# A change to a kernel

A Trainium2 kernel in raw Bass. Each change is traced through the code before it is run; then its result is given, and at the end why.

## The inputs

From the reference program:

~~~python
kernel_name = 'mk_xattn_ffn_d1_seqx_r4_665f51'
~~~

The reference program's inputs, by name, type and shape:

~~~text
x: float32 [16, 256, 256]
ctx_1024: float32 [16, 256, 256]
L0_xattn_Wq: float32 [256, 256]
L0_xattn_bq: float32 [256]
L0_xattn_Wk: float32 [256, 256]
L0_xattn_bk: float32 [256]
L0_xattn_Wv: float32 [256, 256]
L0_xattn_bv: float32 [256]
L0_ffn_Wg: float32 [256, 8]
L0_ffn_W1: float32 [8, 256, 1024]
L0_ffn_b1: float32 [8, 1024]
L0_ffn_W2: float32 [8, 1024, 256]
L0_ffn_b2: float32 [8, 256]
~~~

## The kernel

This version passes the check below. Parts that the changes do not touch are left out, as marked.

~~~python
import math
from contextlib import ExitStack
import numpy as np
import concourse.bass as bass
from concourse import mybir
F32 = mybir.dt.float32
F16 = mybir.dt.float16
BF16 = mybir.dt.bfloat16
I32 = mybir.dt.int32
ALU = mybir.AluOpType
ACT = mybir.ActivationFunctionType
AX = mybir.AxisListType
P = 128
def build(nc, x_d, ctx_d, wq_d, bq_d, wk_d, bk_d, wv_d, bv_d, wg_d, w1_d, b1_d, w2_d, b2_d, out_d):
    B, S, D = x_d.shape
    E, _, FF = w1_d.shape
    N = B * S
    K = max(N * 2 // E, 1)
    NT = N // P
    TP = 4
    NP = NT // TP
    PAIR = TP * P
    DC = D // P
    FC = FF // P
    KT = K // P
    SC = S // P
    EPS = 1e-5
    XS = 4.0
    AS = 16.0
    QS = XS * AS
    PS = 4096.0
    LIFT = PS * QS
    FS = 256.0
    SCORE = 1.0 / (XS * QS * math.sqrt(D))
    HI_ROUNDS, LO_ROUNDS = 8, 7
    LO_BITS = 2 * LO_ROUNDS
    STEP = [float(4 ** (HI_ROUNDS - 1 - r)) for r in range(HI_ROUNDS)] + [4.0 ** -(r + 1) for r in range(LO_ROUNDS)]
    ROUNDS = len(STEP)
    HOTS = 4
    KEEP = 5
    EARLY = 4
    ST_X1 = 4
    NOWHERE = float(N)
    LAST = B * S // P // 4 - 2
    with ExitStack() as stack:
        def sb(name, shape, dt=F32):
            return stack.enter_context(nc.sbuf_tensor(name, shape, dt))
        def sem(name):
            return stack.enter_context(nc.semaphore(name))
        rows_d = nc.dram_tensor("rows_d", [N, D + E], F32).ap()
# ... lines 51 to 97 left out
        HT = NT // 2
# ... lines 99 to 105 left out
        c128 = sb("c128", [P, 1], BF16)
        passed = sb("passed", [P, 4])
        gain = sb("gain", [P, ROUNDS + 2, 4])
        apart12 = sb("apart12", [P, ROUNDS, 2])
        upto3 = sb("upto3", [P, ROUNDS])
        thr3 = sb("thr3", [P, 2])
        t12i = sb("t12i", [P, 2], I32); tshl = sb("tshl", [P, 1], I32); kthi = sb("kthi", [P, 1], I32)
        cnt = sb("cnt", [P, 3], BF16)
        kth_q = sb("kth_q", [P, E])
        above = sb("above", [P, 2, NT, E], BF16)
        tot = sb("tot", [P, 2, 2], BF16)
        place = sb("place", [P, 2, NT, E])
        pos = sb("pos", [P, NT, E], I32)
        loi = sb("loi", [P, NT, E], I32); hii = sb("hii", [P, NT, E], I32)
        lo_e = sb("lo_e", [P, NT, 2], BF16)
        hi_e = sb("hi_e", [P, NT])
        oneh = sb("oneh", [P, NT, P], BF16)
        inhi = sb("inhi", [P, NT, KT])
        val = sb("val", [P, NT, 2, KT], BF16)
        idp = sb("idp", [P, 2, KT])
        ids = sb("ids", [P, KT], I32)
        ids_s = sb("ids_s", [P, KT], I32)
        ex = sb("ex", [P, KT, D + E])
        ge = sb("ge", [P, KT])
        ex16 = ex[:].bitcast(F16)
        exT = sb("exT", [P, 2 * DC, K], F16)
        w1r = sb("w1r", [P, DC, FF]); w2r = sb("w2r", [P, FC, D])
        w1 = [sb(f"w1{i}", [P, DC, FF], F16) for i in "hl"]
        w2 = [sb(f"w2{i}", [P, FC, D], F16) for i in "hl"]
        b1e = sb("b1e", [P, FC])
        b2e = sb("b2e", [P, D])
        g32 = sb("g32", [P, 2, PAIR])
        hid = [xres[:, i * NT // 2:(i + 1) * NT // 2, :].bitcast(F16).rearrange("p t d -> p (t d)")
               .rearrange("p (f k) -> p f k", f=FC) for i in range(2)]
        yt = sb("yt", [P, 2, D])
        yo = sb("yo", [P, KT, D])
        w_raw = ex[:].rearrange("p t d -> p (t d)")[:, 0:3 * DC * D].rearrange("p (w c d) -> p w c d", w=3, c=DC)
        prep = [yo[:].rearrange("p t d -> p (t d)")[:, i * DC * D:(i + 1) * DC * D] for i in range(3)]
        wqc = prep[0].rearrange("p (c d) -> p c d", c=DC)
        wqcT, wkT = ([b.bitcast(F16)[:, i * DC * D:(i + 1) * DC * D].rearrange("p (c d) -> p c d", c=DC) for i in range(2)]
                     for b in prep[1:])
        ident16 = sb("ident16", [P, P], F16)
        x1T = [g32, prob[:].rearrange("p (a b) k -> p a (b k)", a=2)]
        x2T = yo[:].rearrange("p t d -> p (t d)").bitcast(F16)[:, 0:4 * PAIR].rearrange("p (c k) -> p c k", c=4)
        bank = [stack.enter_context(nc.psum_tensor(f"bank{i}", [P, 2, 512], F32)) for i in range(4)]
        A_, B_, C_, D_ = bank
        rowT16 = [a.bitcast(F16)[:, 0:4 * P] for a in (C_[:, 0, :], C_[:, 1, :], D_[:, 1, :], C_[:, 0, :])]
        names = """ld_x0 ld_x1 ld_wqk ld_wv ld_wg ld_b ld_bv ld_b2 ld_c0 ld_c1 ld_half const0 const1 const2 const3 and_s same_s
            w_hi_s w_lo_s b_tr b_col wqk_tr wq_sum_s bq_s wq_off_s wqc_s wqc_hi wqc_lo wk_hi wk_lo
            m_mm m_hi m_lo u_mm ub_s wgc_s
            ln1_st var_s rstd_s ln1_mr ln1_nmr xn_rdy xbv wg_hi_s wg_lo_s
            x_tr x_hi x_lo c_tr c_hi c_lo g_mm g_hi g_lo v_mm v_hi v_lo
            s_mm s_max s_nb s_exp s_ri p_tr p_hi p_lo o_mm o_ev
            ln2_st late_st late_var late_rstd ln2_nmr xn2_pool xn2_rdy row_hi row_lo row_t st_x1 st_xn
            x2_tr x2_ev l_mm l_ev
            gate_r st_gate key_tr key_ev srch_c kint_s khi_s klo_s krel_s thr_s thr3_s srch_cmp srch_act srch_mm t12i_s tshl_s kth_s half_s
            kq_s kq_mm above_s tot_s pref_mm pos_a pos_s split_i early_s
            lo_s hot_s hie_s hi_s val_s id_mm id_ev ids_s_ idss_s gat_a gat_b gat_0 gat_1 gat_2 gat_3 ge_s ident16_s ex_tr ex0_act ex0_dve ext_a ext_b
            ld_w1 ld_w2 w1_hi_s w1_lo_s w2_hi_s w2_lo_s b1e_s b2e_s
            h_mm h_hi h_lo y_mm y_t y_o sc_done tick_g tick_s""".split()
        s = {n: sem(n) for n in names}
        block = stack.enter_context(nc.Block())
        def phase_a(body):
            for n in range(NP + 2):
                body(n, n)
        def runs(n, k, shift):
            return 0 <= k - shift < NP
        LD_X, LD_C = (s["ld_x0"], s["ld_x1"]), (s["ld_c0"], s["ld_c1"])
        def landed(n):
            return 16 * (n // 2 + 1)
        def half(a, h):
            return a[:, :, h * 2 * P:(h + 1) * 2 * P]
        def by_half(b, h):
            return b[:, h, :].rearrange("p (c k) -> p c k", c=2)
        def tiles(n):
            return bass.ds(n * TP, TP)
        @block.sync
        def _(sp):
            xv = x_d.rearrange("b (c p) d -> p (b c) d", p=P)
            cv = ctx_d.rearrange("b (c p) d -> p (b c) d", p=P)
            ov = out_d.rearrange("b (c p) d -> p (b c) d", p=P)
            rv = rows_d.rearrange("(t p) d -> p t d", p=P)
            for i, w_d in enumerate((wq_d, wk_d)):
                sp.dma_start(w_raw[:, i], w_d.rearrange("(c p) e -> p c e", p=P)).then_inc(s["ld_wqk"], 16)
            sp.dma_start(ctx[:, 0, 0:2], cv[:, 0:2, :]).then_inc(s["ld_half"], 16)
            sp.dma_start(ctx[:, 0, 2:TP], cv[:, 2:TP, :]).then_inc(LD_C[0], 16)
            for i in range(2):
                if i:
                    sp.wait_ge(LD_C[0], landed(0))
                    sp.dma_start(ctx[:, 1], cv[:, TP:2 * TP, :]).then_inc(LD_C[1], 16)
                sp.dma_start(xres[:, i * TP:(i + 1) * TP, :], xv[:, i * TP:(i + 1) * TP, :]).then_inc(LD_X[i], 16)
            sp.dma_start(bv_bc[:], bv_d.partition_broadcast(P)).then_inc(s["ld_bv"], 16)
            def body(n, k):
                if n + 2 < NP:
                    sp.wait_ge(s["c_tr"], n + 2)
                    sp.dma_start(ctx[:, n % 2], cv[:, tiles(n + 2), :]).then_inc(LD_C[n % 2], 16)
# ... lines 202 to 223 left out
            def rows_T(e, first):
                for h, (gat, ext) in enumerate((("gat_a", "ext_a"), ("gat_b", "ext_b"))):
                    if first and h == 0:
                        continue
                    sp.wait_ge(s[gat], 8 * KT * (e + h))
                    if not first:
                        sp.wait_ge(s["h_mm"], 2 * FC * (e - 1) + FC * (h + 1))
                    for t in range(h * KT // 2, (h + 1) * KT // 2):
                        sp.dma_start_transpose(exT[:, :, t * P:(t + 1) * P], ex16[:, t, 0:2 * D]).then_inc(s[ext], 16)
            def next_w1(e):
                sp.wait_ge(s["w1_lo_s"], 4 * e)
                sp.dma_start(w1r[:, :, :], w1_d[e].rearrange("(c p) f -> p c f", p=P)).then_inc(s["ld_w1"], 16)
            rows_T(0, True)
            next_w1(1)
            for e in range(1, E):
# ... lines 239 to 241 left out
                if e + 1 < E:
                    next_w1(e + 1)
            sp.wait_ge(s["sc_done"], 16 * KT * E)
            sp.wait_ge(s["st_x1"], 16 * ST_X1)
            sp.wait_ge(s["st_xn"], 16 * NP)
            sp.wait_ge(s["st_gate"], 16)
        @block.gpsimd
        def _(pool):
# ... lines 250 to 269 left out
            pool.memset(lift[:], math.log(LIFT)).then_inc(s["const2"], 1)
            def pairs_of(a, h=None):
                v4 = a[:].rearrange("p (a b) -> p a b", a=2)
                return v4 if h is None else v4[:, h:h + 1]
            def scales(i, first, second):
# ... lines 275 to 281 left out
                pool.tensor_scalar(rstd12[:, which].rearrange("p w (a b) -> p (w a) b", a=2),
                                   st12[:, which].rearrange("p w a k -> p (w a) k")[:, :, 2:6:3],
                                   1.0 / (D * XS * XS), EPS / (XS * XS), ALU.mult, ALU.add).then_inc(s["var_s"], 1)
                pool.wait_ge(s["var_s"], i + 1)
                pool.tensor_tensor(rstd12[:, which], rstd12[:, which], mhalf[:, which], ALU.pow).then_inc(s["rstd_s"], 1)
                pool.wait_ge(s["rstd_s"], i + 1)
                if first:
                    pool.tensor_tensor(pairs_of(nmr1), st1[:, :, 1:6:3], rstd1.rearrange("p (a b) -> p a b", a=2), ALU.mult).then_inc(s["ln1_mr"], 1)
                    pool.wait_ge(s["ln1_mr"], i + 1)
                    pool.tensor_scalar(nmr1[:], nmr1[:], -1.0, XS, ALU.mult, ALU.add).then_inc(s["ln1_nmr"], 1)
            def late_rstd(m):
                i = m - LAST
                pool.wait_ge(s["late_st"], 2 * (i + 1))
                pool.tensor_scalar(pairs_of(rstd2L[:, i]), st2L[:, i, :, 2:6:3], 1.0 / (D * XS * XS), EPS / (XS * XS), ALU.mult, ALU.add).then_inc(s["late_var"], 1)
                pool.wait_ge(s["late_var"], i + 1)
                pool.tensor_tensor(rstd2L[:, i], rstd2L[:, i], mhalf[:, 0], ALU.pow).then_inc(s["late_rstd"], 1)
            def add_bv(n):
                pool.wait_ge(s["xn_rdy"], TP * (n + 1))
                pool.tensor_tensor(xres[:, tiles(n), :], xres[:, tiles(n), :], bv_bc[:].unsqueeze(1).broadcast_to([P, TP, D]), ALU.add).then_inc(s["xbv"], 1)
            def split_rows(m):
                if m >= 1:
# ... lines 303 to 315 left out
            def normed_rows(m):
                for t in range(TP):
                    pool.tensor_scalar(xn2[:, m % 2, t], xres[:, m * TP + t], st2[:, t // 2, 1 + 3 * (t % 2):2 + 3 * (t % 2)], rstd2[:, t:t + 1],
                                       ALU.subtract, ALU.mult).then_inc(s["xn2_pool"], 1)
                pool.wait_ge(s["xn2_pool"], TP * (m + 1))
                split_rows(m)
# ... lines 322 to 329 left out
            for r in range(ROUNDS):
                pool.memset(gain[:, r + r // HI_ROUNDS, 0:3], STEP[r])
                pool.memset(apart12[:, r, 0:1], STEP[r])
                pool.memset(apart12[:, r, 1:2], 2.0 * STEP[r])
                pool.memset(upto3[:, r:r + 1], 3.0 * STEP[r] - 0.5 * STEP[HI_ROUNDS - 1 if r < HI_ROUNDS else ROUNDS - 1])
            pool.memset(gain[:, 0:HI_ROUNDS + 2:HI_ROUNDS + 1, 3:4], 0.0)
            pool.memset(c128[:], 128.0).then_inc(s["srch_c"], 1)
            def body(n, k):
                if 1 <= n < NP:
                    scales(n + 1, n + 1 < NP, n >= 2)
                if runs(n, k, 2) and n - 2 < LAST:
                    normed_rows(n - 2)
                if runs(n, k, -1):
                    add_bv(n + 1)
                if n == NP:
                    late_rstd(LAST)
                    late_rstd(LAST + 1)
                if n == NP + 1:
                    pool.wait_ge(s["xn2_rdy"], TP)
                    split_rows(LAST)
                    pool.wait_ge(s["xn2_rdy"], 2 * TP)
                    split_rows(LAST + 1)
            phase_a(body)
            rows_out = out_d.rearrange("b s d -> (b s) d")
            def gather(e, first, second=False):
                pool.wait_ge(s["ids_s_"], e + 1)
                if second:
                    pool.wait_ge(s["ex_tr"], KT // 2)
                    pool.wait_ge(s["ext_b"], 8 * KT)
                elif not first:
                    pool.wait_ge(s["ext_a"], 8 * KT * (e - 1))
                    pool.wait_ge(s["ext_b"], 8 * KT * e)
                if not first:
                    pool.wait_ge(s["ge_s"], e)
                    if not second:
                        pool.wait_ge(s["tick_g"], e - 1)
                    pool.tensor_tensor(pool_tick[:, 0:1], eps[:, 0:1], eps[:, 0:1], ALU.add).then_inc(s["tick_g"], 1)
                for t in range(KT):
                    pool.indirect_dma_start(out=ex[:, t, :], out_offset=None, in_=rows_d,
                                            in_offset=bass.IndirectOffsetOnAxis(ap=ids[:, t:t + 1], axis=0)
                                            ).then_inc(s["gat_b" if t >= KT // 2 else f"gat_{t}" if first else "gat_a"], 16)
            def scatter(e, first, last=False):
                if not first:
                    pool.wait_ge(s["sc_done"], 16 * KT * e)
                for t in range(KT):
                    pool.wait_ge(s["y_o"], KT * e + t + 1)
                    if not (first or last):
                        pool.wait_ge(s["tick_s"], KT * (e - 1) + t + 1)
                    if not last:
                        pool.tensor_tensor(pool_tick[:, t + 1:t + 2], eps[:, 0:1], eps[:, 0:1], ALU.add).then_inc(s["tick_s"], 1)
                    pool.indirect_dma_start(out=rows_out, out_offset=bass.IndirectOffsetOnAxis(ap=ids_s[:, t:t + 1], axis=0),
                                            in_=yo[:, t, :], in_offset=None, compute_op=ALU.add).then_inc(s["sc_done"], 16)
            pool.wait_ge(s["st_xn"], 16 * NP)
            pool.wait_ge(s["st_gate"], 16)
            gather(0, True)
            pool.wait_ge(s["st_x1"], 16 * ST_X1)
            gather(1, False, True)
            scatter(0, True)
            with pool.Fori(1, E - 1) as e:
                gather(e + 1, False)
                scatter(e, False)
            scatter(E - 1, False, True)
        @block.scalar
        def _(act):
            def hi(dst, src, mm, done, count, scale=1.0, bias=0.0, func=ACT.Identity):
                act.wait_ge(s[mm], count)
                act.activation(dst, src, func, bias=bias, scale=scale).then_inc(s[done], 1)
            def apply_ln1(n):
                act.wait_ge(s["ln1_nmr"], n + 1)
                if n:
                    act.wait_ge(s["x_tr"], n)
                for t in range(TP):
                    act.activation(xn[:, t, :], xres[:, n * TP + t], ACT.Identity,
                                   bias=nmr1[:, t:t + 1], scale=rstd1[:, t:t + 1]).then_inc(s["xn_rdy"], 1)
            def apply_ln2(m, t0=0, t1=TP):
                act.wait_ge(s["ln2_nmr"], m - LAST + 1)
                act.wait_ge(s["row_lo"], TP * (m - 1))
                for t in range(t0, t1):
                    act.activation(xn2[:, m % 2, t], xres[:, m * TP + t], ACT.Identity,
                                   bias=nmr2L[:, m - LAST, t:t + 1], scale=rstd2L[:, m - LAST, t:t + 1]).then_inc(s["xn2_rdy"], 1)
            def x1_evict(m):
                for h in range(2):
                    act.wait_ge(s["x2_tr"], 2 * (m - LAST) + h + 1)
                    act.activation(half(x1T[m - LAST], h), by_half(C_, h), ACT.Copy).then_inc(s["x2_ev"], 1)
            def evict_v(n):
                if n < NP - 1:
                    act.wait_ge(s["v_mm"], n + 1)
                    act.activation(v[0][:, n % 2], D_[:].rearrange("p a (b d) -> p (a b) d", d=D), ACT.Identity).then_inc(s["v_hi"], 1)
                else:
                    for h in range(2):
                        act.wait_ge(s["v_mm"], n + 1 + h)
                        act.activation(v[0][:, n % 2, 2 * h:2 * h + 2], D_[:, h, :].rearrange("p (b d) -> p b d", d=D), ACT.Identity).then_inc(s["v_hi"], 1)
            def w1_hi(e, c):
                act.activation(w1[0][:, c], w1r[:, c], ACT.Copy, scale=FS).then_inc(s["w1_hi_s"], 1)
            act.dma_start(brow[NB1:NB1 + DC, :], bq_d.rearrange("(f p) -> f p", p=P)).then_inc(s["ld_b"], 16)
            act.dma_start(brow[NB1 + DC:NB1 + 2 * DC, :], bk_d.rearrange("(f p) -> f p", p=P)).then_inc(s["ld_b"], 16)
# ... lines 426 to 428 left out
            act.wait_ge(s["b_tr"], 1)
            act.activation(bcol[:], A_[:, 1, 0:NB1 + 2 * DC], ACT.Copy).then_inc(s["b_col"], 1)
            hi(wkT[0].rearrange("p c d -> p (c d)"), B_[:, 1, :], "wqk_tr", "wk_hi", 2, scale=AS)
            hi(wqcT[0], wqc, "wqc_s", "wqc_hi", DC)
# ... lines 433 to 438 left out
            def body(n, k):
# ... lines 440 to 447 left out
                if k == 0:
                    act.wait_ge(s["ld_wg"], 16)
                    act.activation(wg16[:, :, 0:E], wg[:], ACT.Copy, scale=AS).then_inc(s["wg_hi_s"], 1)
                    act.wait_ge(s["const2"], 5)
                if n == NP - 1:
# ... lines 453 to 471 left out
                if runs(n, k, 0):
# ... lines 473 to 475 left out
                    for h in range(2):
                        act.wait_ge(s["s_max"], 2 * n + h + 1)
                        act.activation(nbias[:, 2 * h:2 * h + 2], nmax[:, 2 * h:2 * h + 2], ACT.Identity, bias=lift[:], scale=SCORE).then_inc(s["s_nb"], 1)
                        act.wait_ge(s["s_nb"], 2 * n + h + 1)
                        for t in range(2 * h, 2 * h + 2):
                            act.activation(prob[:, t, :], D_[:, t // 2, (t % 2) * S:(t % 2 + 1) * S], ACT.Exp,
                                           bias=nbias[:, t:t + 1], scale=SCORE,
                                           accum_out=rsum[:, t:t + 1]).then_inc(s["s_exp"], 1)
            phase_a(body)
            act.wait_ge(s["key_tr"], 1)
            act.activation(B_[:, 1, 0:2 * P], A_[:, 0, 0:2 * P], ACT.Sigmoid, scale=1.0 / (XS * AS)).then_inc(s["key_ev"], 1)
            act.activation(keyT[:], A_[:, 0, 0:2 * P].rearrange("p (a b) -> p a b", a=2), ACT.Sigmoid, scale=1.0 / (XS * AS)).then_inc(s["key_ev"], 1)
            act.wait_ge(s["l_ev"], NP)
            act.activation(gate[:], logit[:], ACT.Sigmoid, scale=1.0 / (XS * AS)).then_inc(s["gate_r"], 1)
            for r in range(ROUNDS):
                if r:
# ... lines 492 to 495 left out
                act.activation(thr3[:, r % 2:r % 2 + 1], gain[:, b, 3:4], ACT.Identity, bias=upto3[:, r:r + 1]).then_inc(s["thr3_s"], 1)
                if r == 0:
                    act.wait_ge(s["khi_s"], 1)
                if r == HI_ROUNDS:
                    act.wait_ge(s["krel_s"], 1)
                act.wait_ge(s["thr3_s"], r + 1)
                with nc.allow_low_precision(reason="sums of 256 signs are whole numbers of at most 256"):
                    act.activation(asign[:], khi[:] if r < HI_ROUNDS else krel[:], ACT.Sign, bias=thr3[:, r % 2:r % 2 + 1], scale=-1.0,
                                   accum_out=cnt[:, 2:3]).then_inc(s["srch_act"], 1)
                if 2 <= r < 2 + TP:
                    apply_ln2(LAST + 1, r - 2, r - 1)
                if r == 1:
                    act.wait_ge(s["kint_s"], 2)
                    act.activation(klo[:], C_[:, 1, 0:2 * P].bitcast(I32).rearrange("p (a b) -> p a b", a=2), ACT.Copy,
                                   scale=1.0 / (1 << LO_BITS)).then_inc(s["klo_s"], 1)
            act.activation(act_tick[:], eps[:, 0:1], ACT.Gelu)
            def layer1(e, first):
                act.wait_ge(s["b1e_s"], e + 1)
                for u in range(2 * FC):
                    h, f = u // FC, u % FC
                    act.wait_ge(s["h_mm"], 2 * FC * e + u + 1)
                    src = bank[(u % 4) // 2][:, u % 2, :]
                    if not (first and u < 2):
                        act.wait_ge(s["h_lo"], 2 * FC * e + u - 1)
                    act.activation(g32[:, u % 2, :], src, ACT.Gelu, bias=b1e[:, f:f + 1],
                                   scale=1.0 / (XS * FS))
                    if not first and f == 0:
                        act.wait_ge(s["y_mm"], KT * (e - 1) + (KT // 2) * (h + 1))
                    act.activation(hid[0][:, f, h * 512:(h + 1) * 512], src, ACT.Gelu, bias=b1e[:, f:f + 1],
                                   scale=1.0 / (XS * FS)).then_inc(s["h_hi"], 1)
            def layer2(e, first, last):
                act.wait_ge(s["ge_s"], e + 1)
                if not first:
                    act.wait_ge(s["sc_done"], 16 * KT * e)
                if not last:
                    act.wait_ge(s["ld_w1"], 16 * (e + 2))
                for t in range(KT):
                    if not last and t < DC:
                        w1_hi(e + 1, t)
                    act.wait_ge(s["y_t"], KT * e + t + 1)
                    act.activation(yo[:, t, :], yt[:, t % 2, :], ACT.Copy, scale=ge[:, t:t + 1]).then_inc(s["y_o"], 1)
            for t in range(0, KT // 2, 2):
                act.wait_ge(s["ex_tr"], t + 1)
                act.activation(exT[:, :, t * P:(t + 1) * P], rowT16[t].rearrange("p (c k) -> p c k", c=4), ACT.Copy).then_inc(s["ex0_act"], 1)
            act.wait_ge(s["st_x1"], 16 * ST_X1)
            layer1(0, True)
            layer2(0, True, False)
            with act.Fori(1, E - 1) as e:
                layer1(e, False)
                layer2(e, False, False)
            layer1(E - 1, False)
            layer2(E - 1, False, True)
        @block.vector
        def _(dve):
            def stats(n, st, a, h):
                dve.bn_stats(st[:, h, :], xres[:, n * TP + 2 * h:n * TP + 2 * h + 2, :].rearrange("p t d -> p d t")).then_inc(s[a + "_st"], 1)
            def lo(dst, src, hi_, ready, count, done, scale=None):
                dve.wait_ge(s[ready], count)
                if scale is None:
                    dve.tensor_tensor(dst, src, hi_, ALU.subtract).then_inc(s[done], 1)
                else:
                    dve.scalar_tensor_tensor(dst, src, scale, hi_, ALU.mult, ALU.subtract).then_inc(s[done], 1)
            def w1_lo(e, j):
                c, cols = j // 2, slice((j % 2) * (FF // 2), (j % 2 + 1) * (FF // 2))
                dve.wait_ge(s["w1_hi_s"], DC * e + c + 1)
                dve.scalar_tensor_tensor(w1[1][:, c, cols], w1r[:, c, cols], FS, w1[0][:, c, cols],
                                         ALU.mult, ALU.subtract).then_inc(s["w1_lo_s"], 1)
            def search_constants():
                dve.wait_ge(s["const2"], 1)
                dve.tensor_scalar(apart[:], apart[:], E - 1, None, ALU.bitwise_and).then_inc(s["and_s"], 1)
                dve.wait_ge(s["and_s"], 1)
                dve.tensor_scalar(same16[:], apart[:], 0.0, None, ALU.is_equal).then_inc(s["same_s"], 1)
                dve.wait_ge(s["same_s"], 1)
                dve.wait_ge(s["const1"], 6)
                dve.tensor_tensor(order16[:, 0], same16[:], before16[:], ALU.mult).then_inc(s["early_s"], 1)
                dve.tensor_copy(order16[:, 1:4], same16[:, :].unsqueeze(1).broadcast_to([P, 3, P])).then_inc(s["early_s"], 1)
                dve.tensor_scalar(half16[:], same16[:], -0.5, None, ALU.mult).then_inc(s["half_s"], 1)
            search_constants()
            dve.wait_ge(s["wqk_tr"], 1)
            dve.tensor_reduce(wq_sum[:], B_[:, 0, :].rearrange("p (c d) -> p c d", c=DC), AX.X, ALU.add).then_inc(s["wq_sum_s"], 1)
            dve.wait_ge(s["b_col"], 1)
            dve.tensor_scalar(bq256[:], bcol[:, NB1:NB1 + DC], 1.0 / D, None, ALU.mult).then_inc(s["bq_s"], 1)
            dve.wait_ge(s["wq_sum_s"], 1)
            dve.wait_ge(s["bq_s"], 1)
            dve.scalar_tensor_tensor(wq_off[:], wq_sum[:], -1.0 / D, bq256[:], ALU.mult, ALU.add).then_inc(s["wq_off_s"], 1)
            dve.wait_ge(s["wq_off_s"], 1)
            for c in range(DC):
                dve.tensor_scalar(wqc[:, c, :], B_[:, 0, c * D:(c + 1) * D], wq_off[:, c:c + 1], AS, ALU.add, ALU.mult).then_inc(s["wqc_s"], 1)
            lo(wkT[1].rearrange("p c d -> p (c d)"), B_[:, 1, :], wkT[0].rearrange("p c d -> p (c d)"), "wk_hi", 1, "wk_lo", AS)
            dve.wait_ge(s["wqc_s"], DC)
# ... lines 586 to 593 left out
            def small_results():
                dve.wait_ge(s["u_mm"], 1)
                dve.tensor_scalar(ub[:], B_[:, 0, 0:DC], XS, None, ALU.mult).then_inc(s["ub_s"], 1)
                dve.wait_ge(s["ub_s"], 1)
            def body(n, k):
                def next_stats():
                    dve.wait_ge(s["ln1_nmr"], n + 1)
                    dve.wait_ge(LD_X[(n + 1) % 2], landed(n + 1))
                    for h in range(2):
                        stats(n + 1, st1, "ln1", h)
                def low_v():
                    if n < NP - 1:
                        lo(v[1][:, n % 2], D_[:].rearrange("p a (b d) -> p (a b) d", d=D), v[0][:, n % 2], "v_hi", n + 1, "v_lo")
                    else:
                        for h in range(2):
                            lo(v[1][:, n % 2, 2 * h:2 * h + 2], D_[:, h, :].rearrange("p (b d) -> p b d", d=D),
                               v[0][:, n % 2, 2 * h:2 * h + 2], "v_hi", n + 1 + h, "v_lo")
                def x1_stats(h):
                    m = n - 1
                    if m < LAST:
                        if h == 0 and n >= 2:
                            dve.wait_ge(s["xn2_pool"], TP * (n - 1))
                        st, name = st2, "ln2_st"
                    else:
                        st, name = st2L[:, m - LAST], "late_st"
                    dve.wait_ge(s["o_ev"], TP * m + 2 * h + 2)
                    dve.bn_stats(st[:, h, :], xres[:, m * TP + 2 * h:m * TP + 2 * h + 2, :].rearrange("p t d -> p d t")).then_inc(s[name], 1)
                def late_scale(m):
                    i = m - LAST
                    dve.wait_ge(s["late_rstd"], i + 1)
                    r2, n2 = (a.rearrange("p (a b) -> p a b", a=2) for a in (rstd2L[:, i], nmr2L[:, i]))
                    dve.wait_ge(s["late_rstd"], i + 1)
                    dve.scalar_tensor_tensor(n2, st2L[:, i, :, 1:6:3], -1.0, r2, ALU.mult, ALU.mult).then_inc(s["ln2_nmr"], 1)
                def late_logit(m):
                    i = m - LAST
                    src = (D_[:, 1, 0:TP * E], B_[:, 0, 0:TP * E])[i]
                    dve.wait_ge(s["l_mm"], NP - i)
                    dve.scalar_tensor_tensor(logit[:, tiles(m), :], src.rearrange("p (t e) -> p t e", e=E), AS,
                                             rstd2L[:, i].unsqueeze(2).broadcast_to([P, TP, E]), ALU.mult, ALU.mult).then_inc(s["l_ev"], 1)
                def add_attended(t):
                    if t % 2 == 0:
                        dve.wait_ge(s["o_mm"], TP * (n - 1) + t + 2)
                    xt = xres[:, (n - 1) * TP + t]
                    dve.scalar_tensor_tensor(xt, A_[:, t // 2, (t % 2) * D:(t % 2 + 1) * D], rinv[:, t:t + 1], xt,
                                             ALU.mult, ALU.add).then_inc(s["o_ev"], 1)
                def row_max():
                    for h in range(2):
                        dve.wait_ge(s["s_mm"], 2 * n + h + 1)
                        if n:
                            dve.wait_ge(s["s_nb"], 2 * n)
                        dve.tensor_reduce(nmax[:, 2 * h:2 * h + 2], D_[:, h, :].rearrange("p (b k) -> p b k", k=S), AX.X, ALU.max, negate=True).then_inc(s["s_max"], 1)
# ... lines 645 to 651 left out
                if runs(n, k, 0):
                    for c in range(DC):
                        dve.wait_ge(s["g_hi"], DC * n + c + 1)
                        dve.scalar_tensor_tensor(gT[1][:, c, :], A_[:, c, :], ub[:, c:c + 1], gT[0][:, c, :],
                                                 ALU.add, ALU.subtract).then_inc(s["g_lo"], 1)
                if n == NP - 1:
                    low_v()
# ... lines 659 to 681 left out
                if 0 <= n - 3 < LAST:
                    src = D_ if n == NP else C_
                    dve.wait_ge(s["l_mm"], n - 2)
                    dve.tensor_reduce(logit[:, tiles(n - 3), :], src[:, 0, 0:2 * TP * E].rearrange("p (t a e) -> p t e a", a=2, e=E),
                                      AX.X, ALU.add).then_inc(s["l_ev"], 1)
                if n == NP - 1:
                    dve.wait_ge(s["u_mm"], 2)
                    dve.scalar_tensor_tensor(wgc[:], C_[:, 1, 0:E].unsqueeze(1).broadcast_to([P, DC, E]), -1.0 / D, wg[:],
                                             ALU.mult, ALU.add).then_inc(s["wgc_s"], 1)
                if runs(n, k, 0) and n < NP - 1:
                    row_max()
# ... lines 693 to 704 left out
            def w1_lo_piece(i):
                c, cols = i // 4, slice((i % 4) * (FF // 4), (i % 4 + 1) * (FF // 4))
                if i == 0:
                    dve.wait_ge(s["w1_hi_s"], DC)
                w = dve.scalar_tensor_tensor(w1[1][:, c, cols], w1r[:, c, cols], FS, w1[0][:, c, cols], ALU.mult, ALU.subtract)
                if i % 2:
                    w.then_inc(s["w1_lo_s"], 1)
            def search_round(keys, r):
# ... lines 713 to 716 left out
                if r == 0:
                    dve.tensor_scalar(kint[1], kb, (1 << LO_BITS) - 1, None, ALU.bitwise_and).then_inc(s["kint_s"], 1)
                elif 3 <= r < 3 + 8 // 2 or HI_ROUNDS <= r < HI_ROUNDS + 8 // 2:
                    w1_lo_piece(r - 3 if r < HI_ROUNDS else r - HI_ROUNDS + 8 // 2)
                elif r == ROUNDS - 3:
                    dve.tensor_copy(t12i[:, 0:1], gain[:, HI_ROUNDS, 3:4]).then_inc(s["t12i_s"], 1)
                elif r == ROUNDS - 2:
                    dve.wait_ge(s["t12i_s"], 1)
                    dve.tensor_scalar(tshl[:], t12i[:, 0:1], LO_BITS, None, ALU.logical_shift_left).then_inc(s["tshl_s"], 1)
                dve.wait_ge(s["srch_mm"], r + 1)
                dve.scalar_tensor_tensor(passed[:], A_[:, 1, 0:4], float(K), gain[:, b, :], ALU.is_ge, ALU.mult,
# ... lines 728 to 730 left out
            dve.wait_ge(s["key_ev"], 1)
            dve.tensor_scalar(kint[0], kb, LO_BITS, None, ALU.logical_shift_right).then_inc(s["kint_s"], 1)
            dve.wait_ge(s["kint_s"], 1)
            dve.tensor_copy(khi[:], kint[0].rearrange("p (a b) -> p a b", a=2)).then_inc(s["khi_s"], 1)
# ... lines 735 to 737 left out
            dve.wait_ge(s["klo_s"], 1)
            dve.scalar_tensor_tensor(krel[:], khi[:], gain[:, HI_ROUNDS, 3:4], klo[:], ALU.subtract, ALU.add).then_inc(s["krel_s"], 1)
            dve.wait_ge(s["krel_s"], 1)
            for r in range(HI_ROUNDS, ROUNDS):
                search_round(krel, r)
            dve.tensor_scalar(t12i[:, 1:2], gain[:, ROUNDS + 1, 3:4], float(1 << LO_BITS), None, ALU.mult).then_inc(s["t12i_s"], 1)
            dve.wait_ge(s["t12i_s"], 2)
            dve.wait_ge(s["tshl_s"], 1)
            dve.tensor_tensor(kthi[:], tshl[:], t12i[:, 1:2], ALU.bitwise_or).then_inc(s["kth_s"], 1)
            dve.wait_ge(s["kth_s"], 1)
            kth = kthi[:].bitcast(F32)
            dve.tensor_scalar(kth_q[:], pick[:], kth, None, ALU.mult).then_inc(s["kq_s"], 1)
            dve.wait_ge(s["key_ev"], 2)
            for a, op in enumerate((ALU.is_gt, ALU.is_equal)):
# ... lines 752 to 759 left out
            def split_places(c, e0, e1):
                dve.scalar_tensor_tensor(place[:, :, :, e0:e1].rearrange("p a t e -> p (a t) e"),
                                         B_[:, 0, :].rearrange("p (x e) -> p x e", e=E)[:, :, e0:e1], NOWHERE,
                                         above[:, :, :, e0:e1].rearrange("p a t e -> p (a t) e"),
                                         ALU.subtract, ALU.mult).then_inc(s["pos_a"], 1)
                dve.wait_ge(s["pos_a"], c)
                dve.scalar_tensor_tensor(pos[:, :, e0:e1], place[:, 0, :, e0:e1], NOWHERE, place[:, 1, :, e0:e1],
                                         ALU.add, ALU.add).then_inc(s["pos_s"], 1)
                dve.wait_ge(s["pos_s"], c)
                dve.tensor_scalar(loi[:, :, e0:e1], pos[:, :, e0:e1], P - 1, None, ALU.bitwise_and).then_inc(s["split_i"], 1)
                dve.tensor_scalar(hii[:, :, e0:e1], pos[:, :, e0:e1], int(math.log2(P)), None,
                                  ALU.logical_shift_right).then_inc(s["split_i"], 1)
# ... lines 772 to 774 left out
            def places(e, first):
                if not first:
                    dve.wait_ge(s["id_mm"], e)
                dve.tensor_copy(lo_e[:], loi[:, :, bass.ds(e, 1)].broadcast_to([P, NT, 2])).then_inc(s["lo_s"], 1)
                dve.tensor_copy(hi_e[:], hii[:, :, bass.ds(e, 1)].rearrange("p t o -> p (t o)")).then_inc(s["hie_s"], 1)
                dve.wait_ge(s["hie_s"], e + 1)
                dve.tensor_tensor(inhi[:], iota8[:], hi_e[:, :].unsqueeze(2).broadcast_to([P, NT, KT]), ALU.is_equal).then_inc(s["hi_s"], 1)
                dve.wait_ge(s["hi_s"], e + 1)
                dve.tensor_tensor(val[:, :, 0, :], inhi[:], tileno[:], ALU.mult).then_inc(s["val_s"], 1)
                dve.tensor_scalar(val[:, :, 1, :], inhi[:], partno[:, 0:1], None, ALU.mult).then_inc(s["val_s"], 1)
                dve.wait_ge(s["lo_s"], e + 1)
            def onehot(j):
                part = slice(NT // HOTS * j, NT // HOTS * (j + 1))
                dve.tensor_tensor(oneh[:, part].rearrange("p t (k o) -> p t k o", o=2),
                                  iota16[:].rearrange("p (k o) -> p k o", o=2).unsqueeze(1).broadcast_to([P, NT // HOTS, P // 2, 2]),
                                  lo_e[:, part].unsqueeze(2).broadcast_to([P, NT // HOTS, P // 2, 2]),
                                  ALU.is_equal).then_inc(s["hot_s"], 1)
            def read_list(e, first, from_=D_):
                dve.wait_ge(s["id_mm"], e + 1)
                if not first:
                    dve.wait_ge(s["ids_s_"], e)
                dve.tensor_copy(idp[:], from_[:, 0, 0:2 * KT].rearrange("p (a t) -> p a t", a=2)).then_inc(s["id_ev"], 1)
            def ids_of(e, first):
                dve.wait_ge(s["id_ev"], e + 1)
                if not first:
                    dve.wait_ge(s["idss_s"], e)
                dve.scalar_tensor_tensor(ids[:], idp[:, 0, :], float(P), idp[:, 1, :], ALU.mult, ALU.add).then_inc(s["ids_s_"], 1)
            def keep(e, first):
                if first:
                    for t in range(KT // 2):
                        dve.wait_ge(s[f"gat_{t}"], 16)
                else:
                    dve.wait_ge(s["gat_a"], 8 * KT * e)
                dve.wait_ge(s["gat_b"], 8 * KT * (e + 1))
                if not first:
                    dve.wait_ge(s["y_o"], KT * e)
                    dve.wait_ge(s["sc_done"], 16 * KT * e)
                dve.tensor_copy(ids_s[:], ids[:]).then_inc(s["idss_s"], 1)
                dve.tensor_copy(ge[:], ex[:, :, bass.ds(D + e, 1)].rearrange("p t o -> p (t o)")).then_inc(s["ge_s"], 1)
                dve.tensor_copy(b2e[:], b2_bc[:, bass.ds(e, 1), :].rearrange("p o d -> p (o d)")).then_inc(s["b2e_s"], 1)
            def b1_of(e, first):
                if not first:
                    dve.wait_ge(s["h_hi"], 2 * FC * e)
                dve.tensor_copy(b1e[:], bcol[:, bass.ds(e * FC, FC)]).then_inc(s["b1e_s"], 1)
            def w2_split(e, j, first):
                rows = slice(j * (FC // 4), (j + 1) * (FC // 4))
                if j == 0:
                    dve.wait_ge(s["ld_w2"], 16 * (e + 1))
                    if not first:
                        dve.wait_ge(s["y_mm"], KT * e)
                dve.tensor_scalar(w2[0][:, rows], w2r[:, rows], FS, None, ALU.mult).then_inc(s["w2_hi_s"], 1)
                dve.wait_ge(s["w2_hi_s"], 4 * e + j + 1)
                dve.scalar_tensor_tensor(w2[1][:, rows], w2r[:, rows], FS, w2[0][:, rows],
                                         ALU.mult, ALU.subtract).then_inc(s["w2_lo_s"], 1)
            def expert(e, first, next1, next2):
                b1_of(e, first)
                if not first and next1:
                    read_list(e + 1, False, D_)
                for u in range(2 * FC):
                    h, f = u // FC, u % FC
                    dve.wait_ge(s["h_hi"], 2 * FC * e + u + 1)
                    dve.tensor_tensor(hid[1][:, f, h * 512:(h + 1) * 512], g32[:, u % 2, :], hid[0][:, f, h * 512:(h + 1) * 512],
                                      ALU.subtract).then_inc(s["h_lo"], 1)
                    if u % 2 and u // 2 < 4:
                        w2_split(e, u // 2, first)
                    if u == KEEP:
                        keep(e, first)
                        if next1:
                            ids_of(e + 1, False)
                for t in range(KT):
                    dve.wait_ge(s["y_mm"], KT * e + t + 1)
                    if t == 0:
                        dve.wait_ge(s["b2e_s"], e + 1)
                    if not (first and t < 2):
                        dve.wait_ge(s["y_o"], KT * e + t - 1)
                    dve.scalar_tensor_tensor(yt[:, t % 2, :], C_[:, t % 2, 0:D], 1.0 / FS, b2e[:],
                                             ALU.mult, ALU.add).then_inc(s["y_t"], 1)
                    if next1 and t < 4:
                        w1_lo(e + 1, t)
                    if next2:
                        if t == 0:
                            places(e + 2, False)
                        elif t >= KT - 1 - HOTS:
                            if t < KT - 1:
                                onehot(t - (KT - 1 - HOTS))
            dve.wait_ge(s["const2"], 5)
            places(0, True)
            dve.wait_ge(s["const3"], 1)
            for j in range(HOTS):
                onehot(j)
            read_list(0, True)
            ids_of(0, True)
            split_places(2, 1, E)
            places(1, False)
            for j in range(HOTS):
                onehot(j)
            dve.wait_ge(s["ld_b2"], 16 * E)
            for t in range(1, KT // 2, 2):
                if t == 3:
                    read_list(1, False)
                dve.wait_ge(s["ex_tr"], t + 1)
                dve.tensor_copy(exT[:, :, t * P:(t + 1) * P], rowT16[t].rearrange("p (c k) -> p c k", c=4)).then_inc(s["ex0_dve"], 1)
            expert(0, True, True, True)
            with dve.Fori(1, E - 2) as e:
                expert(e, False, True, True)
            expert(E - 2, False, True, False)
            expert(E - 1, False, False, False)
        @block.tensor
        def _(pe):
            def pairs(out, lhs, rhs, chunks):
                terms = [(a, b, c) for c in range(chunks) for a, b in ((0, 0), (0, 1), (1, 0))]
                for i, (a, b, c) in enumerate(terms):
                    last = pe.matmul(out, lhs(a, c), rhs(b, c), start=i == 0, stop=i == len(terms) - 1)
                return last
            def transposes(out, src, t0, t1):
                for t in range(t0, t1):
                    for c in range(DC):
                        last = pe.transpose(out[:, c, t * P:(t + 1) * P], src[:, t, c * P:(c + 1) * P], ident[:])
                return last
            def x_transposes(n):
                for h in range(2):
                    pe.wait_ge(s["xn_rdy"], TP * n + 2 * h + 2)
                    last = transposes(C_, xn, 2 * h, 2 * h + 2)
                last.then_inc(s["x_tr"], 1)
            def half_T(out, src, h):
                for t in range(2):
                    for c in range(2):
                        last = pe.transpose(out[:, h, (2 * c + t) * P:(2 * c + t + 1) * P],
                                            src[:, 2 * h + t, c * P:(c + 1) * P], ident[:])
                return last
            def keep_awake(out, moving, times):
                for _ in range(times):
                    pe.matmul(out, before16[:], moving, start=True, stop=True)
            NR = NB1 + 2 * DC
# ... lines 909 to 921 left out
            for h in range(2):
                pe.wait_ge(LD_C[0] if h else s["ld_half"], 16)
                half_T(C_, ctx[:, 0], h).then_inc(s["c_tr"], 1)
            pe.wait_ge(s["wqc_s"], DC)
            pe.wait_ge(s["wk_lo"], 1)
# ... lines 927 to 931 left out
            def small_products():
                pe.wait_ge(s["b_col"], 1)
                for d in range(DC):
                    for e in range(DC):
                        last = pe.matmul(B_[:, 0, d:d + 1], wqc[:, e, d * P:(d + 1) * P], bcol[:, NB1 + DC + e:NB1 + DC + e + 1],
                                         start=e == 0, stop=e == DC - 1)
                last.then_inc(s["u_mm"], 1)
            def project_g(n):
                pe.wait_ge(s["c_lo"], n + 2)
                if n == 0:
                    pe.wait_ge(s["m_lo"], 1)
                if n >= 2:
                    pe.wait_ge(s["o_ev"], TP * (n - 1))
                for e in range(DC):
                    pairs(A_[:, e, :], lambda a, d: m_w[a][:, d, e * P:(e + 1) * P],
                          lambda b, d: cT[b][:, d, :], DC).then_inc(s["g_mm"], 1)
            def transpose_p(n):
                for h in range(2):
                    pe.wait_ge(s["s_exp"], TP * (n - 1) + 2 * h + 2)
                    half_T(B_, prob, h).then_inc(s["p_tr"], 1)
            def project_v(n):
                if n == 0:
                    pe.wait_ge(s["w_lo_s"], 1)
                for t in range(TP):
                    if n == 0 and t % 2 == 0:
                        pe.wait_ge(s["c_lo"], t // 2 + 1)
                    last = pairs(D_[:, t // 2, (t % 2) * D:(t % 2 + 1) * D], lambda a, d: cT[a][:, d, t * P:(t + 1) * P],
                                 lambda b, d: wsp[b][:, d, :], DC)
                    if t == TP - 1 or n == NP - 1 and t == 1:
                        last.then_inc(s["v_mm"], 1)
# ... lines 962 to 975 left out
            def attend(n):
                pe.wait_ge(s["v_lo"], n if n < NP else n + 1)
                if n < NP:
                    pe.wait_ge(s["g_lo"], DC * (n + 1))
                for t in range(TP):
                    if t % 2 == 0:
                        pe.wait_ge(s["p_lo"], 2 * (n - 1) + t // 2 + 1)
                    pairs(A_[:, t // 2, (t % 2) * D:(t % 2 + 1) * D], lambda a, c: pT[a][:, c, t * P:(t + 1) * P],
                          lambda b, c: v[b][:, (n - 1) % 2, (t // SC) * SC + c, :], SC).then_inc(s["o_mm"], 1)
            def transpose_ctx(n):
                pe.wait_ge(LD_C[(n + 1) % 2], landed(n + 1))
                if n:
                    pe.wait_ge(s["p_lo"], 2 * n)
                else:
                    pe.wait_ge(s["ub_s"], 1)
                transposes(B_, ctx[:, (n + 1) % 2], 0, TP).then_inc(s["c_tr"], 1)
            def score(n):
                pe.wait_ge(s["g_lo"], DC * (n + 1))
                pe.wait_ge(s["x_lo"], n + 1)
                for t in range(TP):
                    if t == 0 or n == NP - 1 and t == 2:
                        pe.wait_ge(s["v_lo"], n + 1 + t // 2)
                    b0 = (t // SC) * S
                    last = pairs(D_[:, t // 2, (t % 2) * S:(t % 2 + 1) * S], lambda a, e: xT[a][:, e, t * P:(t + 1) * P],
                                 lambda b, e: gT[b][:, e, b0:b0 + S], DC)
                    if t % 2 == 1:
                        last.then_inc(s["s_mm"], 1)
            def transpose_x(n):
                if n >= 3:
                    pe.wait_ge(s["l_ev"], n - 2)
                x_transposes(n + 1)
            def x1_transposes(m):
                if m == LAST:
                    pe.wait_ge(s["l_ev"], LAST - 1)
                    pe.wait_ge(s["wgc_s"], 1)
                else:
                    pe.wait_ge(s["x2_ev"], 2)
                for h in range(2):
                    pe.wait_ge(s["o_ev"], TP * m + 2 * h + 2)
                    half_T(C_, xres[:, m * TP:(m + 1) * TP], h).then_inc(s["x2_tr"], 1)
            def router_sums():
                pe.wait_ge(s["ld_wg"], 16)
                pe.wait_ge(s["const1"], 6)
                for d in range(DC):
                    last = pe.matmul(C_[:, 1, 0:E], onesf[:], wg[:, d, :], start=d == 0, stop=d == DC - 1)
                last.then_inc(s["u_mm"], 1)
# ... lines 1022 to 1098 left out
            def list_part(e, j):
                if j == 0:
                    pe.wait_ge(s["val_s"], 2 * (e + 1))
                pe.wait_ge(s["hot_s"], HOTS * e + j + 1)
                for t in range(NT // HOTS * j, NT // HOTS * (j + 1)):
                    last = pe.matmul(D_[:, 0, 0:2 * KT], oneh[:, t], val[:, t].rearrange("p a j -> p (a j)"),
                                     start=t == 0, stop=t == NT - 1)
                if j == HOTS - 1:
                    last.then_inc(s["id_mm"], 1)
            def list_of(e, first):
                if not first:
                    pe.wait_ge(s["id_ev"], e)
                for j in range(HOTS):
                    list_part(e, j)
            def row_transposes(t):
                pe.wait_ge(s[f"gat_{t}"], 16)
                if t == 3:
                    pe.wait_ge(s["ex0_act"], 1)
                for c in range(4):
                    last = pe.transpose(rowT16[t][:, c * P:(c + 1) * P], ex16[:, t, c * P:(c + 1) * P], ident16[:])
                last.then_inc(s["ex_tr"], 1)
            def early_unit(f, q):
                cols = slice(q * 256, (q + 1) * 256)
                return pairs(bank[f // 2][:, f % 2, cols], lambda a, c: w1[a][:, c, f * P:(f + 1) * P],
                             lambda b, c: exT[:, DC * b + c, cols], DC)
            def expert(e, first, next1, next2):
                pe.wait_ge(s["w1_lo_s"], 4 * (e + 1))
                for u in range(2 * FC):
                    h, f = u // FC, u % FC
                    if first and u < EARLY:
                        early_unit(f, 1).then_inc(s["h_mm"], 1)
                        continue
                    if f == 0:
                        pe.wait_ge(s["ext_b" if h else "ext_a"], 8 * KT * (e + h))
                    if not (first and u < 4):
                        pe.wait_ge(s["h_hi"], 2 * FC * e + u - 3)
                    pairs(bank[(u % 4) // 2][:, u % 2, :], lambda a, c: w1[a][:, c, f * P:(f + 1) * P],
                          lambda b, c: exT[:, DC * b + c, h * 512:(h + 1) * 512], DC).then_inc(s["h_mm"], 1)
                pe.wait_ge(s["w2_lo_s"], 4 * (e + 1))
                for t in range(KT):
                    if t % (KT // 2) == 0:
                        pe.wait_ge(s["h_lo"], 2 * FC * e + FC * (t // (KT // 2) + 1))
                    if not (first and t < 2):
                        pe.wait_ge(s["y_t"], KT * e + t - 1)
                    pairs(C_[:, t % 2, 0:D], lambda a, f: hid[a][:, f, t * P:(t + 1) * P],
                          lambda b, f: w2[b][:, f, :], FC).then_inc(s["y_mm"], 1)
                if next2:
                    list_of(e + 2, False)
# ... lines 1147 to 1172 left out
INS = ["x", "ctx_1024", "L0_xattn_Wq", "L0_xattn_bq", "L0_xattn_Wk", "L0_xattn_bk", "L0_xattn_Wv", "L0_xattn_bv",
       "L0_ffn_Wg", "L0_ffn_W1", "L0_ffn_b1", "L0_ffn_W2", "L0_ffn_b2"]
def kernel(**inputs):
# ... lines 1176 to 1179 left out
    for name in INS:
        a = np.ascontiguousarray(inputs[name])
        arrays[f"in_{name}"] = a
        args.append(nc.dram_tensor(f"in_{name}", a.shape, mybir.dt.from_np(a.dtype), kind="ExternalInput").ap())
    out = nc.dram_tensor("out", inputs["x"].shape, F32, kind="ExternalOutput").ap()
# ... lines 1185 to 1188 left out
~~~

## The check

Each version is built for the chip and then run in the instruction-level simulator with its race detector on. The run must end, and the outputs must be finite and agree with the reference within bounds. A version can fail by a data race, a semaphore race, a deadlock, NaN or inf, wrong values, a read of memory that it has not written, or a refusal by the build. The simulator fills memory that was never written with NaN and refuses most reads of bytes that still belong to an earlier tile. The race detector takes semaphore waits and drains, with what follows from them, as order. Queue order serves between TensorE's matmuls and transposes, except in the row-tile case below; on another engine it does not order a compute instruction's write after an earlier compute instruction's read, whatever the distance. It also counts as data races, when nothing orders them, two engines on one PSUM bank and 32-partition quadrant, reads included; two matmuls from different row tiles of one tiling mode into one bank and quadrant; and two Pool instructions in which different Q7 cores both read or both write the same 16 partitions, the cores being counted from each operand's start partition. A wait on an engine's compute instruction covers its earlier compute instructions. Most reads of SBUF or PSUM bytes last written under another tensor's name are refused, padding included.

## Change 1, to the kernel above

~~~diff
--- before.py
+++ after.py
@@ -139,6 +139,7 @@
                .rearrange("p (f k) -> p f k", f=FC) for i in range(2)]
         yt = sb("yt", [P, 2, D])
         yo = sb("yo", [P, KT, D])
+        b2g = sb("b2g", [P, D]); gfs = sb("gfs", [P, 1])
         w_raw = ex[:].rearrange("p t d -> p (t d)")[:, 0:3 * DC * D].rearrange("p (w c d) -> p w c d", w=3, c=DC)
         prep = [yo[:].rearrange("p t d -> p (t d)")[:, i * DC * D:(i + 1) * DC * D] for i in range(3)]
         wqc = prep[0].rearrange("p (c d) -> p c d", c=DC)
@@ -162,7 +163,7 @@
             kq_s kq_mm above_s tot_s pref_mm pos_a pos_s split_i early_s
             lo_s hot_s hie_s hi_s val_s id_mm id_ev ids_s_ idss_s gat_a gat_b gat_0 gat_1 gat_2 gat_3 ge_s ident16_s ex_tr ex0_act ex0_dve ext_a ext_b
             ld_w1 ld_w2 w1_hi_s w1_lo_s w2_hi_s w2_lo_s b1e_s b2e_s
-            h_mm h_hi h_lo y_mm y_t y_o sc_done tick_g tick_s""".split()
+            h_mm h_hi h_lo y_mm y_t y_o b2g_s gfs_s y_last sc_done tick_g tick_s""".split()
         s = {n: sem(n) for n in names}
         block = stack.enter_context(nc.Block())
         def phase_a(body):
@@ -372,7 +373,10 @@
                 if not first:
                     pool.wait_ge(s["sc_done"], 16 * KT * e)
                 for t in range(KT):
-                    pool.wait_ge(s["y_o"], KT * e + t + 1)
+                    if last and t == KT - 1:
+                        pool.wait_ge(s["y_last"], 1)
+                    else:
+                        pool.wait_ge(s["y_o"], KT * e + t + 1)
                     if not (first or last):
                         pool.wait_ge(s["tick_s"], KT * (e - 1) + t + 1)
                     if not last:
@@ -529,7 +533,10 @@
                     act.wait_ge(s["sc_done"], 16 * KT * e)
                 if not last:
                     act.wait_ge(s["ld_w1"], 16 * (e + 2))
-                for t in range(KT):
+                if last:
+                    act.wait_ge(s["b2e_s"], e + 1)
+                    act.activation(b2g[:], b2e[:], ACT.Copy, scale=ge[:, KT - 1:KT]).then_inc(s["b2g_s"], 1)
+                for t in range(KT - 1 if last else KT):
                     if not last and t < DC:
                         w1_hi(e + 1, t)
                     act.wait_ge(s["y_t"], KT * e + t + 1)
@@ -841,8 +848,18 @@
                         keep(e, first)
                         if next1:
                             ids_of(e + 1, False)
+                if not next1:
+                    dve.wait_ge(s["ge_s"], e + 1)
+                    dve.tensor_scalar(gfs[:], ge[:, KT - 1:KT], 1.0 / FS, None, ALU.mult).then_inc(s["gfs_s"], 1)
                 for t in range(KT):
+                    if not next1 and t == KT - 1:
+                        dve.wait_ge(s["gfs_s"], 1)
+                        dve.wait_ge(s["b2g_s"], 1)
+                        dve.wait_ge(s["sc_done"], 16 * KT * e)
                     dve.wait_ge(s["y_mm"], KT * e + t + 1)
+                    if not next1 and t == KT - 1:
+                        dve.scalar_tensor_tensor(yo[:, t, :], C_[:, t % 2, 0:D], gfs[:], b2g[:], ALU.mult, ALU.add).then_inc(s["y_last"], 1)
+                        continue
                     if t == 0:
                         dve.wait_ge(s["b2e_s"], e + 1)
                     if not (first and t < 2):
~~~

### Trace

Step 1. The diff, hunk by hunk.
- Hunk 1: new SBUF tensors `b2g` [P, D] and `gfs` [P, 1], both F32, allocated after `yo`.
- Hunk 2: three new semaphores, `b2g_s`, `gfs_s`, `y_last`.
- Hunk 3 (Pool): in `scatter`, the last expert's tile KT-1 waits on `y_last` ≥ 1 instead of `y_o`.
- Hunk 4 (ACT): `layer2` with `last` waits `b2e_s`, writes `b2g` = `b2e` × `ge[:, KT-1]`, and runs KT-1 tiles.
- Hunk 5 (DVE): `expert` without `next1` writes `gfs` from `ge`; at tile KT-1 it waits on four semaphores and writes `yo[:, KT-1]` straight from PSUM bank `C_[:, 1]`, skipping `yt` and `y_t`.

Step 2. Shapes. The halves `h * 512:(h + 1) * 512` of `hid` cover K, so K = 1024 and KT = 8. `B_[:, 0, :]` split by `e=E` must have 2·NT groups, so NT·E = 256. `hid` fills half of `xres`, so NT·D = FC·K; with D = 256, NT = 4·FC. K = 2·N/E then gives E = FC. So FC = E = 8 and NT = 32. The last expert is e = 7.

Step 3. Hunk 1, space. Growth is 1024 + 4 bytes per partition plus padding. Lines 51 to 97 hold allocations that are not printed, so the total cannot be formed; the growth is small. The tensors are fresh names, so no view aliases them.

Step 4. Hunk 2. The list holds about 150 names after the addition, against the 256 on the core, of which some are reserved. Each new semaphore has one incrementing instruction: `b2g_s` on ACT, `gfs_s` and `y_last` on DVE. Are any of them traced inside a `Fori`? The DVE loop runs `expert(e, False, True, True)`, so `not next1` is false there; the ACT loop runs `layer2(e, False, False)`. Each increment is emitted once and each threshold is 1, so no other increment can meet these waits.

Step 5. ACT, `b2g`. `layer2(7, False, True)` waits `ge_s` ≥ 8, `sc_done` ≥ 896, then `b2e_s` ≥ 8. `keep` increments `ge_s` and `b2e_s` once per expert, so 8 is reached only by `keep(7)`. Both `b2e` and `ge` are therefore the last expert's values. Could DVE overwrite either during the read? `keep(7)` is the final call. An activation with Copy and `scale=ge[:, t:t+1]` is already the form of the `y_o` instruction; a per-partition scale pointer is legal for ACTIVATE.

Step 6. DVE, `gfs`. The instruction follows the u loop, where `u == KEEP` (5 of 16) called `keep(7)`. A same-engine read after a write needs a semaphore, as the Trainium skill's VectorE page warns; `dve.wait_ge(s["ge_s"], e + 1)` is that wait, at 8. The output is a [P, 1] SBUF tensor with no earlier access. Before its use, `dve.wait_ge(s["gfs_s"], 1)` closes the second read after write.

Step 7. DVE tile loop for e = 7. t = 0 waits `y_mm` ≥ 57, `b2e_s` ≥ 8, `y_o` ≥ 55. t = 3 waits `y_mm` ≥ 60 and `y_o` ≥ 58. t = 6 waits `y_mm` ≥ 63 and `y_o` ≥ 61, then raises `y_t` to 63. ACT runs t = 0..6, waiting `y_t` 57..63 and raising `y_o` to 63. t = 7 waits `gfs_s`, `b2g_s`, `sc_done` ≥ 896, `y_mm` ≥ 64. The `continue` skips only branches guarded by `next1` and `next2`, both false.

Step 8. Does the missing 64th `y_t` or `y_o` starve a waiter? PE at t waits `y_t` ≥ 8·7 + t - 1, at most 62. DVE waits `y_o` at most 61. `keep` waits 56. Pool waits `y_o` 57..63 for t = 0..6, then `y_last`. SP's wait for the scatters counts `sc_done`: 16·8·8 = 1024, and all 64 scatters are still issued. The PE lines 1147 to 1172 and SP lines 239 to 241 are left out; no printed line needs 64.

Step 9. A cycle? DVE t = 7 needs `b2g` from ACT; ACT issues it before its tile loop, after `layer1(7)`, needing `h_mm`, `h_lo`, `keep(7)` and 896 on `sc_done`. `h_lo` and `keep` are earlier on DVE, and scatters of expert 6 need `y_o` only up to 56. DVE tiles 2..6 need ACT's tile work, which follows `b2g`. Nothing points back at t = 7.

Step 10. The new writer of `yo[:, 7]`. Earlier accesses are ACT's write at expert 6 and the scatter DMA reading it. Could `sc_done` ≥ 896 be met while an expert-6 DMA is in flight? Partial counts from a later DMA would do that. Pool, however, runs `pool.wait_ge(s["sc_done"], 16 * KT * e)` with 896 before any expert-7 scatter, so only the first 56 transfers, 56·16 = 896, can reach it. All of them must have finished. `keep(7)` also waits `y_o` ≥ 56, covering ACT's write. The early views: `prep` takes floats 0..1535 of `yo` and `x2T` 0..1023, while tile 7 is 1792..2047, so they do not overlap.

Step 11. PSUM. t = 7 reads `C_[:, 1, 0:D]`; PE writes that bank for t = 7 after `y_t` ≥ 62, meaning DVE finished t = 5. `y_mm` ≥ 64 orders the DVE read after the whole group. While PE writes `C_[:, 1]`, DVE may read t = 6 from `C_[:, 0]`, a separate 2 KiB bank. Omitting `y_t` here releases nothing that PE still awaits in its printed tiles.

Step 12. Operands. `scalar_tensor_tensor` takes one PSUM tensor, a [P, 1] SBUF scalar `gfs`, and the SBUF tensor `b2g`, output SBUF F32. `add_attended` has the same shape, and only one tensor input is in PSUM, which the PSUM page demands. All operands start at partition 0.

Step 13. Pool's scatter of tile 7 waits `y_last` ≥ 1, raised by the writer of `yo[:, 7]`. Its `ids_s` came from `keep(7)`, earlier on DVE, hence covered. The other tiles go out to distinct rows, and expert 6's additions ended at 896.

Step 14. Values. Before: (C/FS + b2e)·ge. Now: C·(ge/FS) + b2e·ge. FS = 256 is a power of two, so `gfs` is an exact scaling for ordinary values, and the difference is rounding in fp32. The bias row and gate column match tile 7.

Step 15. Weighing. No fault was found. The riskiest new access is DVE's write of `yo[:, 7]` against expert 6's scatter read, closed by `dve.wait_ge(s["sc_done"], 16 * KT * e)`. The remaining doubt is in unprinted allocations and PE lines. The forecast is a pass.

Verdict before the run: it passes the check (chance of passing: 93 in 100).

### Result

The version passed the check. It also gave the right result on a Trainium2 chip.

## Why change 1 passed

A near version failed with a semaphore race:

~~~text
SemaphoreRace: DVE (I-2568) increments semaphore 245:y_o from 63 to 64 and is not ordered after Pool (I-796)'s wait for it >= 62, which can be met by Activation (I-1532) (incremented it to 62) and also by this update: on hardware the wait may pass after either.
~~~

From that version to this one:

~~~diff
--- before.py
+++ after.py
@@ -164,5 +164,5 @@
             lo_s hot_s hie_s hi_s val_s id_mm id_ev ids_s_ idss_s gat_a gat_b gat_0 gat_1 gat_2 gat_3 ge_s ident16_s ex_tr ex0_act ex0_dve ext_a ext_b
             ld_w1 ld_w2 w1_hi_s w1_lo_s w2_hi_s w2_lo_s b1e_s b2e_s
-            h_mm h_hi h_lo y_mm y_t y_o b2g_s gfs_s sc_done tick_g tick_s""".split()
+            h_mm h_hi h_lo y_mm y_t y_o b2g_s gfs_s y_last sc_done tick_g tick_s""".split()
         s = {n: sem(n) for n in names}
         block = stack.enter_context(nc.Block())
@@ -374,5 +374,8 @@
                     pool.wait_ge(s["sc_done"], 16 * KT * e)
                 for t in range(KT):
-                    pool.wait_ge(s["y_o"], KT * e + t + 1)
+                    if last and t == KT - 1:
+                        pool.wait_ge(s["y_last"], 1)
+                    else:
+                        pool.wait_ge(s["y_o"], KT * e + t + 1)
                     if not (first or last):
                         pool.wait_ge(s["tick_s"], KT * (e - 1) + t + 1)
@@ -856,5 +859,5 @@
                     dve.wait_ge(s["y_mm"], KT * e + t + 1)
                     if not next1 and t == KT - 1:
-                        dve.scalar_tensor_tensor(yo[:, t, :], C_[:, t % 2, 0:D], gfs[:], b2g[:], ALU.mult, ALU.add).then_inc(s["y_o"], 1)
+                        dve.scalar_tensor_tensor(yo[:, t, :], C_[:, t % 2, 0:D], gfs[:], b2g[:], ALU.mult, ALU.add).then_inc(s["y_last"], 1)
                         continue
                     if t == 0:
~~~

The easiest place to break is the hand-over of the last expert's tiles to Pool, because `yo[:, 7]` is now written by DVE while ACT still writes tiles 0 to 6.

The near version let DVE raise `y_o` as well. At tile 7 its waits were `gfs_s`, `b2g_s`, `sc_done` and `y_mm`. Its last wait on `y_o` was 61, at tile 6. With `y_o` at 61, DVE's increment could supply the 62 that Pool awaits for tile 5, before ACT had written `yo[:, 5]`. Pool would then scatter old bytes. The message names this pair: DVE's increment "from 63 to 64" against Pool's wait "for it >= 62". The rule, from the message, is that a count which increments from unordered engines can meet does not say which one finished.

In the passing version, `.then_inc(s["y_last"], 1)` is the only increment of `y_last`, and Pool uses `pool.wait_ge(s["y_last"], 1)` for tile KT-1 alone. `y_o` is then raised only by ACT, in tile order up to 63, so Pool's waits 57 to 63 each name one ACT write. Before this change ACT wrote all eight tiles, so `y_o` had one producer. That the near version would scatter old bytes on a chip was not run.

The trace in hindsight. The forecast was right. Step 4 decided it: each new semaphore has one incrementing instruction, and step 13 ties `y_last` to the writer of `yo[:, 7]`. Step 8's recount holds: ACT raises `y_o` to 63, Pool waits 57 to 63 for t = 0 to 6, and DVE waits at most 61. The trace did not say why `y_o` itself must not take DVE's unordered increment, and step 15 named the reuse of `yo[:, 7]` as the riskiest access instead.

One sentence of step 7 is false: the `continue` does not skip only branches guarded by `next1` and `next2`. At tile 7 it also skips the wait for `y_o` at 62 and the `yt` write with its `y_t` increment, as steps 1 and 8 say of `y_t`. The skipped wait guards the reuse of `yt`, which tile 7 does not write, so the slip did not change the forecast. Steps 3 and 8 rested on left-out allocations and on left-out PE and SP lines; the pass settles that space sufficed and that nothing waited for a 64th `y_t` or `y_o`.

To carry over. When one tile of a series moves to another engine, check whether its increment goes to the counter the old engine still raises. If nothing orders the two engines' increments, a consumer waiting for an earlier tile can be released by the wrong one, so give the moved tile its own semaphore.
